# A change to a kernel

A Trainium2 kernel in raw Bass. Each change is traced through the code before it is run; then its result is given, and at the end why.

## The reference

~~~python
import numpy as np
import jax
import jax.numpy as jnp
def _softmax(x, axis=-1):
    return jax.nn.softmax(x, axis=axis)
def _gelu(x):
    return jax.nn.gelu(x, approximate=True)
def _silu(x):
    return jax.nn.silu(x)
def _sigmoid(x):
    return jax.nn.sigmoid(x)
def _layernorm(x, axis=-1, eps=1e-05):
    m = jnp.mean(x, axis=axis, keepdims=True)
    v = jnp.var(x, axis=axis, keepdims=True)
    return (x - m) / jnp.sqrt(v + eps)
def _scatter_add(tgt, idx, src, axis=0):
    return tgt.at[idx].add(src)
def _segment_sum(src, seg, n):
    return jax.ops.segment_sum(src, seg, n)
kernel_name = 'mk_macaron_d1_jaxref_r8_598669'
def setup_inputs(seed: int=0):
    np.random.seed(seed)
    _w = jnp.asarray
    def _L0_attn_setup():
        import jax, jax.numpy as jnp
        import numpy as np
        B_SZ, L, H, P = (4, 512, 128, 128)
        R_MIN, R_MAX, MAX_PHASE = (0.0, 1.0, 6.28)
        key = jax.random.key(seed)
        ks = jax.random.split(key, 8)
        inputs = jax.random.normal(ks[0], (B_SZ, L, H), dtype=jnp.float32)
        u1 = jax.random.uniform(ks[1], (P,))
        nu = -0.5 * jnp.log(u1 * (R_MAX ** 2 - R_MIN ** 2) + R_MIN ** 2)
        nu_log = jnp.log(nu)
        u2 = jax.random.uniform(ks[2], (P,))
        theta_log = jnp.log(MAX_PHASE * u2)
        B_re = jax.random.normal(ks[3], (P, H)) * jnp.sqrt(0.5 / P)
        B_im = jax.random.normal(ks[4], (P, H)) * jnp.sqrt(0.5 / P)
        C_re = jax.random.normal(ks[5], (H, P)) * jnp.sqrt(1.0 / H)
        C_im = jax.random.normal(ks[6], (H, P)) * jnp.sqrt(1.0 / H)
        D = jax.random.normal(ks[7], (H,))
        diag_lambda = jnp.exp(-jnp.exp(nu_log) + 1j * jnp.exp(theta_log))
        gamma_log = jnp.log(jnp.sqrt(1.0 - jnp.abs(diag_lambda) ** 2))
        return {'inputs': inputs, 'nu_log': nu_log.astype(jnp.float32), 'theta_log': theta_log.astype(jnp.float32), 'B_re': B_re.astype(jnp.float32), 'B_im': B_im.astype(jnp.float32), 'C_re': C_re.astype(jnp.float32), 'C_im': C_im.astype(jnp.float32), 'D': D.astype(jnp.float32), 'gamma_log': gamma_log.astype(jnp.float32)}
    _L0_attn_in = _L0_attn_setup()
    def _L0_ffn_setup():
        import jax, jax.numpy as jnp
        import numpy as np
        DIM = 128
        HIDDEN = 512
        N_EXPERTS = 8
        K = 2
        TEMP = 1.0
        def _expert_ffn(xf, wa, ba, wb, bb):
            h = xf @ wa.T + ba
            h1, h2 = jnp.split(h, 2, axis=-1)
            h = jax.nn.silu(h1) * h2
            return h @ wb.T + bb
        key = jax.random.key(seed)
        ks = jax.random.split(key, 7)
        s = 0.02
        x = jax.random.normal(ks[0], (4, 256, DIM), dtype=jnp.float32)
        router_w = jax.random.normal(ks[1], (N_EXPERTS, DIM), dtype=jnp.float32) * s
        router_b = jnp.zeros((N_EXPERTS,), dtype=jnp.float32)
        w1 = jax.random.normal(ks[2], (N_EXPERTS, 2 * HIDDEN, DIM), dtype=jnp.float32) * s
        b1 = jnp.zeros((N_EXPERTS, 2 * HIDDEN), dtype=jnp.float32)
        w2 = jax.random.normal(ks[3], (N_EXPERTS, DIM, HIDDEN), dtype=jnp.float32) * s
        b2 = jnp.zeros((N_EXPERTS, DIM), dtype=jnp.float32)
        return {'x': x, 'router_w': router_w, 'router_b': router_b, 'w1': w1, 'b1': b1, 'w2': w2, 'b2': b2}
    _L0_ffn_in = _L0_ffn_setup()
    _d = {'L0_attn_inputs': _L0_attn_in['inputs'], 'L0_attn_nu_log': _L0_attn_in['nu_log'], 'L0_attn_theta_log': _L0_attn_in['theta_log'], 'L0_attn_B_re': _L0_attn_in['B_re'], 'L0_attn_B_im': _L0_attn_in['B_im'], 'L0_attn_C_re': _L0_attn_in['C_re'], 'L0_attn_C_im': _L0_attn_in['C_im'], 'L0_attn_D': _L0_attn_in['D'], 'L0_attn_gamma_log': _L0_attn_in['gamma_log'], 'L0_ffn_router_w': _L0_ffn_in['router_w'], 'L0_ffn_router_b': _L0_ffn_in['router_b'], 'L0_ffn_w1': _L0_ffn_in['w1'], 'L0_ffn_b1': _L0_ffn_in['b1'], 'L0_ffn_w2': _L0_ffn_in['w2'], 'L0_ffn_b2': _L0_ffn_in['b2']}
    _x0 = _d['L0_attn_inputs']
    _d['L0_attn_inputs'] = jax.random.normal(jax.random.fold_in(jax.random.key(seed), 1), (4, 1024, 128), dtype=_x0.dtype)
    del _x0
    return _d
def reference(L0_attn_inputs, L0_attn_nu_log, L0_attn_theta_log, L0_attn_B_re, L0_attn_B_im, L0_attn_C_re, L0_attn_C_im, L0_attn_D, L0_attn_gamma_log, L0_ffn_router_w, L0_ffn_router_b, L0_ffn_w1, L0_ffn_b1, L0_ffn_w2, L0_ffn_b2):
    def _L0_attn_ref(inputs, nu_log, theta_log, B_re, B_im, C_re, C_im, D, gamma_log):
        import jax, jax.numpy as jnp
        import numpy as np
        B_SZ, L, H, P = (4, 512, 128, 128)
        R_MIN, R_MAX, MAX_PHASE = (0.0, 1.0, 6.28)
        batch_size, input_length, _ = inputs.shape
        Lambda = jnp.exp(-jnp.exp(nu_log) + 1j * jnp.exp(theta_log))
        Bmat = B_re + 1j * B_im
        Cmat = C_re + 1j * C_im
        gamma = jnp.exp(gamma_log)
        B_norm = Bmat * gamma[:, None]
        def apply_step(elem_i, elem_j):
            a_i, bu_i = elem_i
            a_j, bu_j = elem_j
            return (a_j * a_i, a_j * bu_i + bu_j)
        Ls = jnp.broadcast_to(Lambda, (batch_size, input_length, Lambda.shape[0]))
        Bu = jnp.einsum('ph,blh->blp', B_norm, inputs.astype(B_norm.dtype))
        _, xs = jax.lax.associative_scan(apply_step, (Ls, Bu), axis=1)
        Cx = jnp.einsum('hp,blp->blh', Cmat, xs).real
        Du = D * inputs
        return Cx + Du
    def _L0_ffn_ref(x, router_w, router_b, w1, b1, w2, b2):
        import jax, jax.numpy as jnp
        import numpy as np
        DIM = 128
        HIDDEN = 512
        N_EXPERTS = 8
        K = 2
        TEMP = 1.0
        def _expert_ffn(xf, wa, ba, wb, bb):
            h = xf @ wa.T + ba
            h1, h2 = jnp.split(h, 2, axis=-1)
            h = jax.nn.silu(h1) * h2
            return h @ wb.T + bb
        b, t, d = x.shape
        logits = (x @ router_w.T + router_b) / TEMP
        topk_val, topk_idx = jax.lax.top_k(logits, K)
        weights = jax.nn.softmax(topk_val, axis=-1)
        xf = x.reshape(-1, d)
        outs = jax.vmap(_expert_ffn, in_axes=(None, 0, 0, 0, 0))(xf, w1, b1, w2, b2)
        outs = jnp.transpose(outs, (1, 0, 2))
        idx = topk_idx.reshape(-1, K)
        gathered = jnp.take_along_axis(outs, idx[:, :, None], axis=1)
        combined = (gathered * weights.reshape(-1, K, 1)).sum(axis=1)
        return combined.reshape(b, t, d)
    x = L0_attn_inputs
    x = x + 0.5 * _L0_ffn_ref(_layernorm(x, axis=-1), L0_ffn_router_w, L0_ffn_router_b, L0_ffn_w1, L0_ffn_b1, L0_ffn_w2, L0_ffn_b2)
    x = x + _L0_attn_ref(_layernorm(x, axis=-1), L0_attn_nu_log, L0_attn_theta_log, L0_attn_B_re, L0_attn_B_im, L0_attn_C_re, L0_attn_C_im, L0_attn_D, L0_attn_gamma_log)
    x = x + 0.5 * _L0_ffn_ref(_layernorm(x, axis=-1), L0_ffn_router_w, L0_ffn_router_b, L0_ffn_w1, L0_ffn_b1, L0_ffn_w2, L0_ffn_b2)
    return x
_drawn_inputs = setup_inputs
def setup_inputs(seed=0):
    import zlib
    import numpy as np
    out = dict(_drawn_inputs(seed))
    spreads = {'L0_ffn_router_b': (0.0, 0.355), 'L0_ffn_b1': (0.0, 0.8), 'L0_ffn_b2': (0.0, 0.1)}
    factors = {'L0_ffn_w1': 8.0, 'L0_ffn_w2': 8.0}
    for name, (base, spread) in spreads.items():
        noise = np.random.default_rng([zlib.crc32(name.encode()), seed]).standard_normal(out[name].shape)
        drawn = base * np.exp(spread * noise) if base else spread * noise
        out[name] = jnp.asarray(drawn.astype(out[name].dtype))
    for name, factor in factors.items():
        out[name] = (out[name] * factor).astype(out[name].dtype)
    return out
~~~

## The kernel

This version passes the check below. Parts that the changes do not touch are left out, as marked.

~~~python
from contextlib import ExitStack
import concourse.bass as bass
from concourse import mybir
FP32 = mybir.dt.float32
FP16 = mybir.dt.float16
I32 = mybir.dt.int32
ACT = mybir.ActivationFunctionType
ALU = mybir.AluOpType
AX = mybir.AxisListType.X
P = 128
BATCH, SEQ = 4, 1024
TOK = BATCH * SEQ
GT = SEQ // P
NE, HID, TOPK = 8, 512, 2
HB = HID // P
SLOT = 256
NTILE = TOPK * TOK // SLOT + NE - 1
REG = TOK + SLOT
ROWW = P + 2
# ... lines 20 to 27 left out
BUFS = 2
STEP = 4
PEEL = 6
H0, H1 = 1, 1 + (NTILE - PEEL) // STEP
REST = PEEL + (H1 - H0) * STEP
HALF = SEQ // 2
CHUNK = 4
NC = SEQ // CHUNK
CQ = GT // CHUNK
TURNS = SEQ.bit_length() - 1
def macaron_block(nc, x, nu_log, theta_log, b_re, b_im, c_re_t, c_im_t, d_vec, gamma_log,
                  router_t, router_b, w1_t, b1_t, w2_t, b2, out):
    ctx = ExitStack()
    with ctx:
        def sb(name, shape, dt=FP32):
# ... lines 43 to 49 stand in the diff
        xn = sb("xn", [P, 2, GT, P])
        xnt = sb("xnt", [P, 3, SEQ])
        rows = sb("rows", [P, TOPK, BATCH, GT, ROWW])
        bn = sb("bn", [P, GT, 6])
        mv = sb("mv", [P, 2, GT, 2])
        newton = sb("newton", [P, 3, 2, GT])
        guess_i = sb("guess_i", [P, 2, GT], I32)
# ... lines 57 to 63 stand in the diff
        w1l = sb("w1l", [P, NE * 2 * HID], FP16)
        w2h = sb("w2h", [P, NE * HB * P], FP16)
        w2l = sb("w2l", [P, NE * HB * P], FP16)
        wst = sb("wst", [P, 2, 2 * HID + HB * P])
        b1g = sb("b1g", [P, NE, 2 * HB])
        bias = sb("bias", [P, STEP, 2 * HB])
        b2p = sb("b2p", [2, NE * P], FP16)
        rwt = sb("rwt", [P, NE])
        rbb = sb("rbb", [P, NE])
        rev_i = sb("rev_i", [P, 2 * NE + NTILE], I32)
        rev_f = sb("rev_f", [P, 2 * NE + NTILE])
        dest_i = sb("dest_i", [P, TOPK, BATCH, GT], I32)
        lg = sb("lg", [P, GT, NE])
# ... lines 77 to 82 left out
        oh = sb("oh", [P, 2, GT, NE], FP16)
        seen = sb("seen", [P, 2, BATCH + 1, NE], FP16)
# ... lines 85 to 89 left out
        slotf = sb("slotf", [P, GT, NE])
        slot1 = sb("slot1", [P, GT])
        slot_i = sb("slot_i", [P, TOPK, 2, BATCH, GT], I32)
        cnt = sb("cnt", [P, NE])
        cnt_i = sb("cnt_i", [P, NE], I32)
        ntile = sb("ntile", [P, NE])
        upto = sb("upto", [P, NE])
        ones8 = sb("ones8", [P, NE])
        unused = sb("unused", [P, 4])
        base8 = sb("base8", [P, NE])
        toff = sb("toff", [P, NTILE])
        tex = sb("tex", [P, NTILE])
        toff_i = sb("toff_i", [P, 2, NTILE], I32)
# ... lines 103 to 112 stand in the diff
        b_pow = sb("b_pow", [P, 2, CHUNK, P])
        bt_pow = sb("bt_pow", [P, 2, CHUNK, P])
        c_pow = sb("c_pow", [P, 2, CHUNK + 1, P])
        k_lag = sb("k_lag", [P, CHUNK, P])
        diag_d = sb("diag_d", [P, P])
        vec = sb("vec", [P, 4])
        lam = sb("lam", [P, 4])
        double = sb("double", [P, TURNS])
        trig = sb("trig", [P, 8, TURNS])
        turns_i = sb("turns_i", [P, TURNS], I32)
        ex = sb("ex", [P, 3, 4])
        ex_i = sb("ex_i", [P, 2, 4], I32)
        radius = sb("radius", [P, 3])
        power = sb("power", [P, 4, CHUNK])
        ctab = sb("ctab", [P, NC])
        stab = sb("stab", [P, NC])
        states = sb("states", [P, 2, 2, NC + 1])
        b2b = yin[0:2, 0, :, :, :].rearrange("p k t d -> p k (t d)")
        b2h = yin[0:2, 1, :, :, :].rearrange("p k t d -> p k (t d)").bitcast(FP16)
        ge_hi, ge_lo = [b[:, :, :].rearrange("p j s -> p (j s)")[:, 0:NTILE * NE].rearrange("p (t e) -> p t e", e=NE)
                        for b in (gate, act)]
        gate_flat, act_flat = [b[:, :, :].rearrange("p j s -> p (j s)") for b in (gate, act)]
        rot = [gate_flat[:, i * NC:(i + 1) * NC] for i in range(4)]
        yre, yim = [act_flat[:, i * NC:(i + 1) * NC] for i in range(2)]
        scaled = [b[:, i * P:(i + 1) * P] for b in (gate_flat, act_flat) for i in range(2 * HID // P)]
        acth = sb("acth", [P, BUFS, HB, SLOT], FP16)
        actl = sb("actl", [P, BUFS, HB, SLOT], FP16)
# ... lines 140 to 154 stand in the diff
        s_b1u = sem("s_b1u")
        s_rstd = sem("s_rstd")
        s_xn = sem("s_xn")
        s_tr = sem("s_tr")
        s_xnt = sem("s_xnt")
        s_hi = sem("s_hi")
        s_low = sem("s_low")
        s_ypair = sem("s_ypair")
        s_logit = sem("s_logit")
        s_lg = sem("s_lg")
        s_dif = sem("s_dif")
        s_edif = sem("s_edif")
        s_oh = sem("s_oh")
        s_rank = sem("s_rank")
        s_slot = sem("s_slot")
        s_sent = sem("s_sent")
        s_cnt = sem("s_cnt")
        s_tab = sem("s_tab")
# ... lines 173 to 180 stand in the diff
        s_gate = [sem(f"s_gate{j}") for j in range(HB)]
        s_act = [sem(f"s_act{j}") for j in range(HB)]
        s_acth = [sem(f"s_acth{i}") for i in range(2)]
        s_actl = [sem(f"s_actl{i}") for i in range(2)]
        s_down = sem("s_down")
        s_yout = sem("s_yout")
        s_ygo = sem("s_ygo")
        s_xgo = sem("s_xgo")
        s_ysent = [sem(f"s_ysent{i}") for i in range(STEP)]
        s_yin = [[sem(f"s_yin{i}_{k}") for k in range(TOPK)] for i in range(2)]
        s_x1 = sem("s_x1")
        s_x1_pool = sem("s_x1_pool")
        s_row = sem("s_row")
# ... lines 194 to 208 left out
        def xnt_of(n):
            kind, f, g = order[n]
            return g % 2 if kind == "lru" else 2
        def sent_before(f, tile):
            count = lambda n: (n - tile % STEP + STEP - 1) // STEP
            return f * count(NTILE) + count(tile)
# ... lines 215 to 218 left out
        def wait(eng, semaphore, value):
            if not (isinstance(value, int) and value <= 0):
                eng.wait_ge(semaphore, value)
        def expert_tiles(eng, f, tile):
            def peeled(t):
                tile(t, t, lambda u: f * NTILE + t + u, lambda u, each: each * sent_before(f, t + u))
            for t in range(PEEL):
                peeled(t)
            with eng.Fori(H0, H1) as h:
# ... lines 228 to 232 left out
                for t in range(PEEL, PEEL + STEP):
                    tile(t, value(STEP, t - STEP), lambda u: value(STEP, f * NTILE + t + u - STEP),
                         lambda u, each: value(each, each * (sent_before(f, t + u) - 1)))
            for t in range(REST, NTILE):
# ... lines 237 to 239 left out
        def _(sp):
# ... lines 241 to 244 left out
            for g in range(BATCH):
                for c in range(2):
                    ts = slice(c * GT // 2, (c + 1) * GT // 2)
                    sp.dma_start(xres[:, g, ts, :], x[g].rearrange("(p t) d -> p t d", p=P)[:, ts, :])\
                        .then_inc(s_xin[g], 16)
                if g == 0:
                    for dst, src in small:
                        sp.dma_start(dst, src).then_inc(s_small, 16)
            for e in range(NE):
                if e >= 2:
                    sp.wait_ge(s_wl, 2 * (e - 1))
                sp.dma_start(wst[:, e % 2, 0:2 * HID], w1_t[:, e, :]).then_inc(s_w[e % 2], 16)
                sp.dma_start(wst[:, e % 2, 2 * HID:], w2_t[:, e, :]).then_inc(s_w[e % 2], 16)
            for f in range(2):
                sp.wait_ge(s_tab, f + 1)
# ... lines 260 to 278 stand in the diff
                        .then_inc(s_bias[t % STEP], 16)
                sp.wait_ge(s_b1u, 1)
                expert_tiles(sp, f, load)
                for t in range(NTILE - STEP, NTILE):
                    sp.wait_ge(s_ysent[t % STEP], 32 * (sent_before(f, t) + 1))
                for g in range(BATCH):
                    n = f * BATCH + g
                    if n >= 2:
                        sp.wait_ge(*added(n - 2))
                    for k in range(TOPK):
                        sp.dma_start(yin[:, n % 2, k, :, :],
                                     y_dram[f].rearrange("(k b p t) d -> k b p t d", k=TOPK, b=BATCH, p=P)[k, g])\
                            .then_inc(s_yin[n % 2][k], 16)
            for g in range(BATCH):
                sp.wait_ge(*added(BATCH + g))
                sp.dma_start(out[g].rearrange("(p t) d -> p t d", p=P), xres[:, g, :, :]).then_inc(s_out, 16)
            sp.wait_ge(s_out, 16 * BATCH)
        @block.gpsimd
        def _(pool):
            pool.memset(ident[:, :], 0.0).then_inc(s_pool, 1)
            pool.memset(before[:, :], 1.0).then_inc(s_pool, 1)
            pool.iota(rev_i[:, 0:NE], pattern=[[-1, NE]], base=NE, channel_multiplier=0).then_inc(s_pool, 1)
            pool.iota(rev_i[:, NE:2 * NE], pattern=[[REG, NE]], base=0, channel_multiplier=0).then_inc(s_pool, 1)
            pool.iota(rev_i[:, 2 * NE:], pattern=[[1, NTILE]], base=0, channel_multiplier=0).then_inc(s_pool, 1)
            pool.iota(dest_i[:, :, :, :], pattern=[[TOK, TOPK], [SEQ, BATCH], [1, GT]], base=0,
                      channel_multiplier=GT).then_inc(s_pool, 1)
            pool.wait_ge(s_pool, 2)
            pool.affine_select(out=ident[:, :], in_=ident[:, :], compare_op=ALU.not_equal, fill=1.0, base=0,
                               pattern=[[-1, P]], channel_multiplier=1).then_inc(s_pool, 1)
            pool.affine_select(out=before[:, :], in_=before[:, :], compare_op=ALU.is_gt, fill=0.0, base=0,
                               pattern=[[1, P]], channel_multiplier=-1).then_inc(s_pool, 1)
            pool.memset(ones16[:, :], 1.0).then_inc(s_pool, 1)
            for m in range(TURNS):
                ins = pool.memset(double[:, m:m + 1], float(1 << m))
            ins.then_inc(s_pool, 1)
            def send_rows(f, g):
                pool.wait_ge(s_slot, f * BATCH + g + 1)
                for k in range(TOPK):
                    if k > 0:
                        pool.wait_ge(s_row, f * BATCH + g + 1)
# ... lines 319 to 332 stand in the diff
                for r in range(2):
                    pool.indirect_dma_start(
                        out=y_dram[f],
                        out_offset=bass.IndirectOffsetOnAxis(ap=dest[:, t % STEP, r:r + 1], axis=0),
                        in_=yout[:, t % STEP, r, :], in_offset=None, bounds_check=last_row,
                        oob_is_err=False).then_inc(s_ysent[t % STEP], 16)
            def pair_outputs(f, g):
                n = f * BATCH + g
                for k in range(TOPK):
                    pool.wait_ge(s_yin[n % 2][k], 16 * (n // 2 + 1))
                pool.tensor_tensor(yin[:, n % 2, 0, :, :], yin[:, n % 2, 0, :, :], yin[:, n % 2, 1, :, :],
                                   ALU.add).then_inc(s_ypair, 1)
            def add_outputs(f, g):
# ... lines 346 to 349 left out
            for f in range(2):
                for g in range(BATCH):
                    send_rows(f, g)
                take_meta(0, lambda u: f * NTILE + u, lambda u, each: each * sent_before(f, u))
                def tile(t, s, n, dma):
                    if t + 1 < NTILE:
                        take_meta(t + 1, lambda u: n(u + 1), lambda u, each: dma(u + 1, each))
# ... lines 357 to 363 left out
        def _(act_e):
            def normalise(n):
                kind, f, g = order[n]
# ... lines 367 to 377 left out
            def transposed(n):
                kind, f, g = order[n]
                if kind == "ffn" and f * BATCH + g > 0:
                    act_e.wait_ge(s_logit, f * BATCH + g)
                if kind == "lru" and g >= 2:
                    act_e.wait_ge(s_cx, 2 * (g - 1))
                for c in range(2):
                    act_e.wait_ge(s_tr, 2 * n + c + 1)
                    nc.scalar.copy(xnt[:, xnt_of(n), c * HALF:(c + 1) * HALF], t_ps[c][:, :]).then_inc(s_xnt, 1)
            def high_part(f, g):
                n = number["ffn", f, g]
                act_e.wait_ge(s_xn, 2 * n + 2)
                if f > 0:
                    act_e.wait_ge(s_sent, 16 * TOPK * BATCH * GT)
# ... lines 392 to 405 left out
            def weight_high(e):
                act_e.wait_ge(s_w[e % 2], 32 * (e // 2 + 1))
                nc.scalar.mul(w1h[:, e * 2 * HID:(e + 1) * 2 * HID], wst[:, e % 2, 0:2 * HID], WS).then_inc(s_wh, 1)
                nc.scalar.mul(w2h[:, e * HB * P:(e + 1) * HB * P], wst[:, e % 2, 2 * HID:], WS).then_inc(s_wh, 1)
# ... lines 410 to 423 left out
            nc.scalar.mul(b2h[:, 1, 0:NE * P], b2h[:, 0, 0:NE * P], ident[0:2, 0:1]).then_inc(s_b2, 1)
            def gates(t, j, n):
                act_e.wait_ge(s_up[j], n(1))
                nc.scalar.activation(gate[:, j, :], up_ps[j][:, 0:SLOT], ACT.Silu, scale=1.0 / WS,
                                     bias=bias[:, t % STEP, j:j + 1]).then_inc(s_gate[j], 1)
            def act_high(t, half, n):
                act_e.wait_ge(s_act[2 * half + 1], n(1))
                if half == 0:
                    wait(act_e, s_down, n(1 - BUFS))
                nc.scalar.copy(acth[:, t % BUFS, 2 * half:2 * half + 2, :],
                               act[:, 2 * half:2 * half + 2, :]).then_inc(s_acth[half], 1)
            def weighted(t, n, dma):
                act_e.wait_ge(s_dest, n(1))
                wait(act_e, s_ysent[t % STEP], dma(0, 32))
                act_e.wait_ge(s_down, n(1))
                for r in range(2):
                    ins = nc.scalar.mul(yout[:, t % STEP, r, :], y_ps[t % BUFS][:, r * P:(r + 1) * P],
                                        weight[:, t % STEP, r:r + 1])
                ins.then_inc(s_yout, 1)
            def tile(t, s, n, dma):
                act_e.wait_ge(s_bias[t % STEP], dma(STEP, 16))
# ... lines 445 to 450 left out
                if t >= 1:
                    weighted(t - 1, lambda u: n(u - 1), lambda u, each: dma(u - 1, each))
            for f in range(2):
# ... lines 454 to 473 left out
                t = NTILE - 1
                weighted(t, lambda u: f * NTILE + t + u, lambda u, each: each * sent_before(f, t + u))
        @block.vector
        def _(dve):
            count = [0]
            def link(ins):
                count[0] += 1
                ins.then_inc(s_chain, 1)
                dve.wait_ge(s_chain, count[0])
            V = nc.vector
            def over_e(a):
                return a.unsqueeze(2).to_broadcast([P, GT, NE])
            def over_t(a):
                return a.unsqueeze(1).to_broadcast([P, GT, NE])
            V.memset(ones8[:, :], 1.0).then_inc(s_ones, 1)
            V.memset(seen[:, :, 0, :], 0.0)
# ... lines 490 to 496 stand in the diff
                    ins = V.tensor_copy(rows[:, k, g, :, P:P + 1],
                                        dest_i[:, k, g, :].unsqueeze(2))
            link(ins)
            def measure(n):
                kind, f, g = order[n]
                for t in range(GT):
                    ins = V.bn_stats(bn[:, t, :], xres[:, g, t, :])
                link(ins)
                for t in range(GT):
                    ins = V.bn_aggr(mv[:, n % 2, t, :], bn[:, t, :])
                link(ins)
            def scales(n, count):
# ... lines 509 to 552 left out
            def weights_and_slots(f, g):
# ... lines 554 to 558 left out
                for k in range(TOPK):
                    link(V.tensor_copy(rows[:, k, g, :, P + 1:P + 2], wk[:, k, :].unsqueeze(2)))
# ... lines 561 to 570 left out
            def tile_table(f):
                dve.wait_ge(s_cnt, f + 1)
                link(V.tensor_copy(cnt[:, :], rank_ps[:, 128:128 + NE]))
                link(V.tensor_scalar(cnt_i[:, :], cnt[:, :], float(SLOT - 1), None, ALU.add))
                link(V.tensor_scalar(cnt_i[:, :], cnt_i[:, :], SLOT.bit_length() - 1, None, ALU.logical_shift_right))
# ... lines 576 to 579 left out
                def grid(a):
                    return a.unsqueeze(1).to_broadcast([P, NTILE, NE])
                link(V.tensor_tensor(ge_hi[:, :, :], tiles.unsqueeze(2).to_broadcast([P, NTILE, NE]),
# ... lines 583 to 585 left out
                link(V.tensor_tensor(ge_lo[:, :, :], tiles.unsqueeze(2).to_broadcast([P, NTILE, NE]),
                                     grid(ntile[:, :]), ALU.is_ge))
                link(V.tensor_tensor(ge_lo[:, :, :], ge_lo[:, :, :], ge_hi[:, :, :], ALU.subtract))
                link(V.scalar_tensor_tensor(base8[:, :], ntile[:, :], -float(SLOT), rev_f[:, NE:2 * NE],
# ... lines 590 to 592 left out
                link(V.scalar_tensor_tensor(toff[:, :], tiles, float(SLOT), toff[:, :], ALU.mult, ALU.add))
                unused = ge_hi[:, :, NE - 1]
                link(V.scalar_tensor_tensor(ge_lo[:, :, 0], tiles, -float(SLOT), unused, ALU.mult, ALU.mult))
                link(V.scalar_tensor_tensor(ge_lo[:, :, 0], unused, float(NE * REG), ge_lo[:, :, 0],
# ... lines 597 to 600 left out
            def weight_low(e):
                for i, (hi, lo, a, b) in enumerate(((w1h, w1l, 0, 2 * HID), (w2h, w2l, 2 * HID, 2 * HID + HB * P))):
# ... lines 603 to 626 left out
            angle, turns, half, square, sine, cosine, c_all, s_all = [trig[:, i, :] for i in range(8)]
            def magnitudes():
# ... lines 629 to 633 left out
                V.tensor_scalar(diag_d[:, :], ident[:, :], vec[:, 3:4], None, ALU.mult)
# ... lines 635 to 638 left out
            def turns_of_angle():
                dve.wait_ge(s_pool, 10)
# ... lines 641 to 645 left out
                link(V.tensor_scalar(half, angle, 0.5, None, ALU.mult))
                link(V.tensor_tensor(square, half, half, ALU.mult))
# ... lines 648 to 663 left out
                link(V.tensor_tensor(sine, sine, half, ALU.mult))
# ... lines 665 to 750 left out
            V.tensor_scalar(b1g[:, :, HB:2 * HB], b1g[:, :, HB:2 * HB], WS, None, ALU.mult).then_inc(s_b1u, 1)
# ... lines 752 to 754 left out
                row_parts(0, g)
                choose(0, g)
                if g > 0:
                    weight_low(2 * g - 2)
                weights_and_slots(0, g)
                if g > 0:
                    weight_low(2 * g - 1)
            tile_table(0)
            for e in (NE - 2, NE - 1):
                weight_low(e)
            dve.wait_ge(s_b2, 3)
            link(V.tensor_tensor(b2b[:, 0, :], b2b[:, 1, :], b2h[:, 0, 0:NE * P], ALU.subtract))
            V.scalar_tensor_tensor(b2p[:, :], b2b[:, 0, :], ident[0:2, 1:2], b2h[:, 1, 0:NE * P],
# ... lines 768 to 777 stand in the diff
                V.scalar_tensor_tensor(act[:, j, :], up_ps[j][:, SLOT:], bias[:, t % STEP, HB + j:HB + j + 1],
                                       gate[:, j, :], ALU.add, ALU.mult).then_inc(s_act[j], 1)
            def act_low(t, half, n):
                dve.wait_ge(s_acth[half], n(1))
                h2 = slice(2 * half, 2 * half + 2)
# ... lines 783 to 796 stand in the diff
                    power_matrices()
                    turn_tables()
                    for g in range(2):
                        add_outputs(0, g)
                        statistics(number["lru", 0, g])
                    add_outputs(0, 2)
                    measure(number["lru", 0, 2])
                    recurrence(0)
                    for g in range(BATCH):
                        ffn = number["ffn", 1, g]
                        add_recurrence(g)
                        measure(ffn)
                        scales(ffn, 2 if g + 2 < BATCH else 1)
                        if 0 < g < BATCH - 1:
                            weights_and_slots(1, g - 1)
                        if g + 1 < BATCH:
                            recurrence(g + 1)
                        if g == 0:
                            add_outputs(0, 3)
                            measure(number["lru", 0, 3])
                        row_parts(1, g)
                        choose(1, g)
# ... lines 819 to 825 stand in the diff
                for k in range(TOPK):
                    dve.wait_ge(s_yin[n % 2][k], 16 * (n // 2 + 1))
                    ins = V.tensor_tensor(xres[:, g, :, :], xres[:, g, :, :], yin[:, n % 2, k, :, :], ALU.add)
                    if k < TOPK - 1:
                        link(ins)
                ins.then_inc(s_x1, 1)
        @block.tensor
        def _(pe):
            T = nc.tensor
            def transpose_rows(n):
                for c in range(2):
                    pe.wait_ge(s_xn, 2 * n + c + 1)
                    if n >= 1:
                        pe.wait_ge(s_xnt, 2 * (n - 1) + c + 1)
                    for j in range(4):
                        ins = T.transpose(t_ps[c][:, j * P:(j + 1) * P], xn[:, n % 2, 4 * c + j, :], ident[:, :])
                    ins.then_inc(s_tr, 1)
            def logits(f, g):
# ... lines 844 to 847 left out
                for t in range(GT):
                    ins = T.matmul(logit_ps[:, t * NE:(t + 1) * NE], xnt[:, 2, t * P:(t + 1) * P], rwt[:, :],
                                   start=True, stop=True)
                ins.then_inc(s_logit, 1)
            def rank(f, g):
                q = f * BATCH + g
                pe.wait_ge(s_oh, q + 1)
                if q >= 1:
                    pe.wait_ge(s_slot, q)
                ranks = rank_ps[:, 0:GT * NE].rearrange("p (t e) -> p t e", e=NE)
                T.matmul(ranks, before[:, :], oh[:, q % 2, :, :], start=True, stop=False)
                for t in range(GT - 1):
                    m = GT - 1 - t
                    T.matmul(ranks[:, t + 1:, :], ones16[:, :],
                             oh[:, q % 2, t, :].unsqueeze(1).to_broadcast([P, m, NE]), start=False, stop=False)
                T.matmul(ranks, ones16[:, :], seen[:, f, g, :].unsqueeze(1).to_broadcast([P, GT, NE]),
                         start=False, stop=True).then_inc(s_rank, 1)
                if g == BATCH - 1:
                    pe.wait_ge(s_lg, q + 1)
# ... lines 867 to 873 stand in the diff
                logits(0, g)
                if g + 1 < BATCH:
                    transpose_rows(g + 1)
                rank(0, g)
            def lru_matrices():
                pe.wait_ge(s_bpow, 1)
                pe.wait_ge(s_yout, NTILE)
                for i in range(2):
                    for k in range(CHUNK):
                        ins = T.transpose(y_ps[i][:, k * P:(k + 1) * P], b_pow[:, i, k, :], ident[:, :])
                    ins.then_inc(s_btr, 1)
                for k in range(CHUNK):
                    o = up_ps[3][:, k * P:(k + 1) * P]
                    if k == 0:
                        T.matmul(o, ident[:, :], diag_d[:, :], start=True, stop=False)
                    T.matmul(o, b_pow[:, 0, 0, :], c_pow[:, 0, k, :], start=(k > 0), stop=False)
                    ins = T.matmul(o, b_pow[:, 1, 0, :], c_pow[:, 1, k, :], start=False, stop=True)
                ins.then_inc(s_btr, 1)
            def bu(g):
# ... lines 893 to 897 left out
                for i in range(2):
                    for j in range(CHUNK):
                        ins = T.matmul(up_ps[i][:, 0:NC], bt_pow[:, i, CHUNK - 1 - j, :], tokens[:, j, :, :],
                                       start=(j == 0), stop=(j == CHUNK - 1))
                ins.then_inc(s_bu, 1)
            def cx(g, from_tokens):
# ... lines 904 to 907 left out
                for q in range(CQ):
                    for j in range(CHUNK):
                        o = y_ps[q][:, j * P:(j + 1) * P]
                        if from_tokens:
                            for i in range(j + 1):
                                t = q * CHUNK + i
                                T.matmul(o, xnt[:, g % 2, t * P:(t + 1) * P], k_lag[:, j - i, :],
                                         start=(j == 0 and i == 0), stop=False)
                        else:
                            for i in range(2):
                                ins = T.matmul(o, states[:, g % 2, i, q:q + CQ * (P - 1) + 1:CQ],
                                               c_pow[:, i, j + 1, :], start=False,
# ... lines 920 to 949 stand in the diff
                bias_at = pe.snap(e_reg * P)
                pe.wait_ge(s_actl[1], n(1))
                for r in range(2):
                    o = y_ps[t % BUFS][:, r * P:(r + 1) * P]
                    rs = slice(r * P, (r + 1) * P)
                    T.matmul(o, ones16[0:2, :], b2p[:, bass.ds(bias_at, P)], start=True, stop=False)
                    for c in range(HB):
                        T.matmul(o, acth[:, t % BUFS, c, rs], w2h[:, bass.ds(at[c], P)], start=False, stop=False)
                        T.matmul(o, acth[:, t % BUFS, c, rs], w2l[:, bass.ds(at[c], P)], start=False, stop=False)
                        ins = T.matmul(o, actl[:, t % BUFS, c, rs], w2h[:, bass.ds(at[c], P)], start=False,
# ... lines 960 to 971 stand in the diff
                kept.clear()
                kept[t] = True
                kept["expert"] = e_reg
            for f in range(2):
                b = f * NTILE
                if f > 0:
                    lru_matrices()
                    transpose_rows(number["lru", 0, 0])
                    pe.wait_ge(s_bt, 2)
                    bu(0)
                    transpose_rows(number["lru", 0, 1])
                    pe.wait_ge(s_bt, 3)
                    cx(0, True)
                    cx(0, False)
                    for g in range(BATCH):
                        if g + 1 < BATCH:
                            bu(g + 1)
                            cx(g + 1, True)
                        transpose_rows(number["ffn", 1, g])
                        logits(1, g)
                        if g + 2 < BATCH:
                            transpose_rows(number["lru", 0, g + 2])
                        if g + 1 < BATCH:
                            cx(g + 1, False)
                        rank(1, g)
                else:
# ... lines 998 to 1004 stand in the diff
                        kept.clear()
                    tile(f, t, s, n, dma, kept)
                expert_tiles(pe, f, run)
                down(expert_of(f, NTILE - 1), NTILE - 1, lambda u: b + NTILE - 1 + u)
def _laid_out(inputs):
    import numpy as np
    a = {k.replace("L0_", ""): np.asarray(v) for k, v in inputs.items()}
    col = lambda v: v.reshape(P, 1)
    row = lambda v: v.reshape(-1)
    return [
        ("x", a["attn_inputs"]), ("nu_log", col(a["attn_nu_log"])), ("theta_log", col(a["attn_theta_log"])),
        ("b_re", a["attn_B_re"]), ("b_im", a["attn_B_im"]),
        ("c_re_t", a["attn_C_re"].T), ("c_im_t", a["attn_C_im"].T),
        ("d_vec", col(a["attn_D"])), ("gamma_log", col(a["attn_gamma_log"])),
        ("router_t", a["ffn_router_w"].T), ("router_b", row(a["ffn_router_b"])),
        ("w1_t", a["ffn_w1"].transpose(2, 0, 1)),
        ("b1_t", a["ffn_b1"].reshape(NE, 2 * HB, P).transpose(2, 0, 1)),
        ("w2_t", a["ffn_w2"].reshape(NE, P, HB, P).transpose(3, 0, 2, 1).reshape(P, NE, HB * P)),
        ("b2", row(a["ffn_b2"])),
    ]
def kernel(**inputs):
# ... lines 1026 to 1031 left out
    for name, a in _laid_out(inputs):
        a = np.ascontiguousarray(a)
        arrays[f"in_{name}"] = a
        args.append(nc.dram_tensor(f"in_{name}", a.shape, mb.dt.from_np(a.dtype), kind="ExternalInput").ap())
    args.append(nc.dram_tensor("out_0", (BATCH, SEQ, P), mb.dt.float32, kind="ExternalOutput").ap())
# ... lines 1037 to 1039 left out
~~~

## The check

Each version is built for the chip and then run in the instruction-level simulator with its race detector on. The run must end, and the outputs must be finite and agree with the reference within bounds. A version can fail by a data race, a semaphore race, a deadlock, NaN or inf, wrong values, a read of memory that it has not written, or a refusal by the build. The simulator fills memory that was never written with NaN and refuses most reads of bytes that still belong to an earlier tile.

## Change 1, to the kernel above

~~~diff
--- before.py
+++ after.py
@@ -43,7 +43,7 @@
             return ctx.enter_context(nc.sbuf_tensor(name, shape, dt))
         def sem(name):
             return ctx.enter_context(nc.semaphore(name))
-        rows_dram = [nc.dram_tensor(f"rows{f}", [NE * REG + SLOT, ROWW], FP32, kind="Internal").ap() for f in range(2)]
+        rows_dram = [nc.dram_tensor(f"rows{f}", [NE * REG + SLOT, 2 * ROWW], FP16, kind="Internal").ap() for f in range(2)]
         y_dram = [nc.dram_tensor(f"y{f}", [TOPK * TOK, P], FP32, kind="Internal").ap() for f in range(2)]
         xres = sb("xres", [P, BATCH, GT, P])
         yin = sb("yin", [P, 2, TOPK, GT, P])
@@ -57,7 +57,6 @@
         rstd = sb("rstd", [P, 2, GT])
         shift = sb("shift", [P, 2, GT])
         ident = sb("ident", [P, P])
-        ident16 = sb("ident16", [P, P], FP16)
         before = sb("before", [P, P], FP16)
         ones16 = sb("ones16", [P, P], FP16)
         w1h = sb("w1h", [P, NE * 2 * HID], FP16)
@@ -103,10 +102,10 @@
         tex_i = sb("tex_i", [P, 2, NTILE], I32)
         pad_i = sb("pad_i", [P, 2, NE], I32)
         padrow = sb("padrow", [P, 2, ROWW])
-        xt = sb("xt", [P, STEP, 2, ROWW])
+        meta = sb("meta", [P, STEP, 2, 2])
         dest = sb("dest", [P, STEP, 2], I32)
         weight = sb("weight", [P, STEP, 2])
-        xt_t = sb("xt_t", [P, BUFS, 2, SLOT], FP16)
+        xt_t = sb("xt_t", [P, STEP, 2, SLOT], FP16)
         gate = sb("gate", [P, HB, SLOT])
         act = sb("act", [P, HB, SLOT])
         yout = sb("yout", [P, STEP, 2, P])
@@ -140,15 +139,15 @@
         bank = [ctx.enter_context(nc.psum_tensor(f"bank{i}", [P, 512], FP32)) for i in range(8)]
         up_ps, y_ps, t_ps = bank[0:4], bank[4:6], bank[6:8]
         rows16 = rows[:, :, :, :, 0:P].bitcast(FP16)
-        xt16 = xt[:, :, :, 0:P].bitcast(FP16)
+        sent_rows = rows[:, :, :, :, :].bitcast(FP16)
+        pad_rows = padrow[:, :, :].bitcast(FP16)
+        meta16 = meta[:, :, :, :].bitcast(FP16)
         logit_ps, rank_ps = bank[2], bank[3]
-        t16 = [t[:, :].bitcast(FP16) for t in t_ps]
         s_xin = [sem(f"s_xin{g}") for g in range(BATCH)]
         s_small = sem("s_small")
         s_w = [sem(f"s_w{i}") for i in range(2)]
         s_pool = sem("s_pool")
         s_b2 = sem("s_b2")
-        s_const = sem("s_const")
         s_ones = sem("s_ones")
         s_wh = sem("s_wh")
         s_wl = sem("s_wl")
@@ -173,8 +172,7 @@
         s_pad = sem("s_pad")
         s_chain = sem("s_chain")
         s_xt = [sem(f"s_xt{i}") for i in range(STEP)]
-        s_t = sem("s_t")
-        s_xtt = sem("s_xtt")
+        s_meta = [sem(f"s_meta{i}") for i in range(STEP)]
         s_dest = sem("s_dest")
         s_bias = [sem(f"s_bias{i}") for i in range(STEP)]
         s_up = [sem(f"s_up{j}") for j in range(HB)]
@@ -260,19 +258,21 @@
                 for e in range(NE):
                     row0 = sp.value_load(pad_i[0:1, f, e:e + 1], min_val=0, max_val=NE * REG - SLOT)
                     sp.dma_start(rows_dram[f][bass.ds(row0, SLOT), :].rearrange("(p r) w -> p r w", r=2),
-                                 padrow[:, :, :]).then_inc(s_pad, 16)
+                                 pad_rows).then_inc(s_pad, 16)
                 sp.dma_start(rows_dram[f][NE * REG:NE * REG + SLOT, :].rearrange("(p r) w -> p r w", r=2),
-                             padrow[:, :, :]).then_inc(s_pad, 16)
+                             pad_rows).then_inc(s_pad, 16)
                 def load(t, s, n, dma):
                     row0 = sp.value_load(toff_i[0:1, f, bass.ds(s, 1)], min_val=0, max_val=NE * REG)
                     if t == 0:
                         sp.wait_ge(s_pad, 16 * (NE + 1) * (f + 1))
                         sp.wait_ge(s_sent, 16 * TOPK * BATCH * GT * (f + 1))
-                    wait(sp, s_t, n(1 - STEP))
+                    wait(sp, s_up[HB - 1], n(1 - STEP))
+                    sp.dma_start_transpose(xt_t[:, t % STEP, :, :], rows_dram[f][bass.ds(row0, SLOT), 0:2 * P])\
+                        .then_inc(s_xt[t % STEP], 16)
                     wait(sp, s_dest, n(1 - STEP))
-                    sp.dma_start(xt[:, t % STEP, :, :],
-                                 rows_dram[f][bass.ds(row0, SLOT), :].rearrange("(p r) w -> p r w", r=2))\
-                        .then_inc(s_xt[t % STEP], 16)
+                    sp.dma_start(meta16[:, t % STEP, :, :],
+                                 rows_dram[f][bass.ds(row0, SLOT), 2 * P:].rearrange("(r p) w -> p r w", p=P))\
+                        .then_inc(s_meta[t % STEP], 16)
                     expert = sp.value_load(tex_i[0:1, f, bass.ds(s, 1)], min_val=0, max_val=NE - 1)
                     wait(sp, s_act[HB - 1], n(1 - STEP))
                     sp.dma_start(bias[:, t % STEP, :].unsqueeze(1), b1g[:, bass.ds(expert, 1), :])\
@@ -319,14 +319,14 @@
                     for t in range(GT):
                         pool.indirect_dma_start(
                             out=rows_dram[f], out_offset=bass.IndirectOffsetOnAxis(ap=slot_i[:, k, f, g, t:t + 1], axis=0),
-                            in_=rows[:, k, g, t, :], in_offset=None).then_inc(s_sent, 16)
+                            in_=sent_rows[:, k, g, t, :], in_offset=None).then_inc(s_sent, 16)
             last_row = pool.to_reg(TOPK * TOK - 1)
             def take_meta(t, n, dma):
-                pool.wait_ge(s_xt[t % STEP], dma(STEP, 16))
+                pool.wait_ge(s_meta[t % STEP], dma(STEP, 16))
                 wait(pool, s_ysent[t % STEP], dma(0, 32))
                 pool.sem_inc(s_xgo, 1)
-                pool.tensor_copy(dest[:, t % STEP, :], xt[:, t % STEP, :, P])
-                pool.tensor_copy(weight[:, t % STEP, :], xt[:, t % STEP, :, P + 1]).then_inc(s_dest, 1)
+                pool.tensor_copy(dest[:, t % STEP, :], meta[:, t % STEP, :, 0])
+                pool.tensor_copy(weight[:, t % STEP, :], meta[:, t % STEP, :, 1]).then_inc(s_dest, 1)
             def send_y(f, t, n):
                 pool.wait_ge(s_yout, n(1))
                 pool.sem_inc(s_ygo, 1)
@@ -490,7 +490,6 @@
             link(V.memset(padrow[:, :, :], 0.0))
             link(V.memset(padrow[:, :, P:P + 1], float(OUTSIDE)))
             dve.wait_ge(s_pool, 9)
-            V.tensor_copy(ident16[:, :], ident[:, :]).then_inc(s_const, 1)
             link(V.tensor_copy(rev_f[:, :], rev_i[:, :]))
             for k in range(TOPK):
                 for g in range(BATCH):
@@ -768,10 +767,6 @@
                                    ALU.mult, ALU.add).then_inc(s_b2, 1)
             magnitudes()
             turns_of_angle()
-            def take_tile(t, n):
-                dve.wait_ge(s_t, n(1))
-                V.tensor_copy(xt_t[:, t % BUFS, :, :].rearrange("p a s -> p (a s)"),
-                              t16[t % BUFS][:, 0:2 * SLOT]).then_inc(s_xtt, 1)
             def activate(t, j, n):
                 wait(dve, s_actl[j // 2], n(0))
                 dve.wait_ge(s_gate[j], n(1))
@@ -783,14 +778,10 @@
                 V.tensor_tensor(actl[:, t % BUFS, h2, :], act[:, h2, :], acth[:, t % BUFS, h2, :],
                                 ALU.subtract).then_inc(s_actl[half], 1)
             def tile(t, s, n, dma):
-                if 0 < t < NTILE - 1:
-                    take_tile(t + 1, lambda u: n(u + 1))
                 for j in range(3):
                     activate(t, j, n)
                 act_low(t, 0, n)
                 activate(t, 3, n)
-                if t == 0:
-                    take_tile(t + 1, lambda u: n(u + 1))
                 act_low(t, 1, n)
             for f in range(2):
                 if f > 0:
@@ -819,7 +810,6 @@
                         if g >= BATCH - 2:
                             weights_and_slots(1, g)
                     tile_table(1)
-                take_tile(0, lambda u: f * NTILE + u)
                 expert_tiles(dve, f, tile)
             for g in range(BATCH):
                 n = BATCH + g
@@ -867,7 +857,7 @@
                     pe.wait_ge(s_slot, q + 1)
                     T.matmul(rank_ps[:, 128:128 + NE], ones16[:, :], seen[:, f, BATCH, :],
                              start=True, stop=True).then_inc(s_cnt, 1)
-            pe.wait_ge(s_const, 1)
+            pe.wait_ge(s_pool, 9)
             transpose_rows(0)
             pe.wait_ge(s_small, 16 * 12)
             for g in range(BATCH):
@@ -920,30 +910,22 @@
                                                stop=(j == CHUNK - 1 and i == 1))
                     if not from_tokens:
                         ins.then_inc(s_cx, 1)
-            def transpose_tile(t, n, landed):
-                pe.wait_ge(s_xt[t % STEP], landed)
-                for a in range(2):
-                    for r in range(2):
-                        ins = T.transpose(t16[t % BUFS][:, (2 * a + r) * P:(2 * a + r + 1) * P],
-                                          xt16[:, t % STEP, r, a * P:(a + 1) * P], ident16[:, :])
-                ins.then_inc(s_t, 1)
             def expert_of(f, s):
                 return nc.values_load(tex_i[0:1, f, bass.ds(s, 1)], engines=[mybir.EngineType.PE], min_val=0,
                                       max_val=NE - 1,
                                       skip_runtime_bounds_check_because="VectorE made the table's experts: "
                                       "0 .. NE, and at most NE - 1")
-            def up(e_reg, t, n):
+            def up(e_reg, t, n, landed):
+                pe.wait_ge(s_xt[t % STEP], landed)
                 for j in range(HB):
                     for half in range(2):
                         at = pe.snap(e_reg * (2 * HID) + (half * HID + j * P))
-                        if t < 2 and j == 0 and half == 0:
-                            pe.wait_ge(s_xtt, n(1))
                         if half == 0:
                             wait(pe, s_act[j], n(0))
                         o = up_ps[j][:, half * SLOT:(half + 1) * SLOT]
-                        T.matmul(o, w1h[:, bass.ds(at, P)], xt_t[:, t % BUFS, 0, :], start=True, stop=False)
-                        T.matmul(o, w1h[:, bass.ds(at, P)], xt_t[:, t % BUFS, 1, :], start=False, stop=False)
-                        ins = T.matmul(o, w1l[:, bass.ds(at, P)], xt_t[:, t % BUFS, 0, :], start=False, stop=True)
+                        T.matmul(o, w1h[:, bass.ds(at, P)], xt_t[:, t % STEP, 0, :], start=True, stop=False)
+                        T.matmul(o, w1h[:, bass.ds(at, P)], xt_t[:, t % STEP, 1, :], start=False, stop=False)
+                        ins = T.matmul(o, w1l[:, bass.ds(at, P)], xt_t[:, t % STEP, 0, :], start=False, stop=True)
                     ins.then_inc(s_up[j], 1)
             def down(e_reg, t, n):
                 at = [pe.snap(e_reg * (HB * P) + c * P) for c in range(HB)]
@@ -960,12 +942,8 @@
                                        stop=(c == HB - 1))
                 ins.then_inc(s_down, 1)
             def tile(f, t, s, n, dma, kept):
-                if 0 < t < NTILE - 1:
-                    transpose_tile(t + 1, lambda u: n(u + 1), dma(1 + STEP, 16))
                 e_reg = expert_of(f, s)
-                up(e_reg, t, n)
-                if t == 0:
-                    transpose_tile(t + 1, lambda u: n(u + 1), dma(1 + STEP, 16))
+                up(e_reg, t, n, dma(STEP, 16))
                 if t >= 1:
                     last = kept["expert"] if t - 1 in kept else expert_of(f, s - 1)
                     down(last, t - 1, lambda u: n(u - 1))
@@ -998,7 +976,6 @@
                     pe.wait_ge(s_wl, 2 * NE)
                     pe.wait_ge(s_b2, 4)
                 pe.wait_ge(s_tab, f + 1)
-                transpose_tile(0, lambda u: b + u, 16 * (sent_before(f, 0) + 1))
                 kept = {}
                 def run(t, s, n, dma):
                     if t in (PEEL, REST):
~~~

### Trace

1. The hunks, in order.
- `rows_dram` becomes `[NE * REG + SLOT, 2 * ROWW]` FP16, which is 260 elements and still 520 bytes a row.
- `ident16` goes.
- `xt` is replaced by `meta` `[P, STEP, 2, 2]`; `xt_t` grows from BUFS to STEP slots.
- FP16 views `sent_rows`, `pad_rows` and `meta16` appear; `xt16`, `t16` and `s_const` go.
- `s_t` and `s_xtt` go; `s_meta[4]` appears.
- SP: the pad DMAs use the view; `load` issues a transposing DMA into `xt_t` and a small DMA into `meta16`.
- Pool: the row scatter uses `sent_rows`; `take_meta` waits on `s_meta` and reads `meta`.
- Vector: the `ident16` copy and `take_tile` go.
- Tensor: `s_const` becomes `s_pool` 9; `transpose_tile` goes; `up` waits on `s_xt` and reads `xt_t[:, t % STEP]`.

2. Shapes. ROWW = 130, so `2 * ROWW` = 260. `sent_rows[:, k, g, t, :]` has 260 FP16 elements and matches one DRAM row. The scatter index counts rows on axis 0, and the row pitch stays 520 bytes. `pad_rows` is [128, 2, 260], against 256 rows split as (p r). The transpose source is [256, 256] FP16 and the destination is [128, 2, 256]. The meta source is columns 256 to 259, four FP16, and `meta16[:, t % STEP, :, :]` is [128, 2, 4]. All agree.

3. Is the slot order still consistent? Formerly partition p, lane r held row 2p+r, and column `(2 * a + r) * P + p` came from that row. Now a straight transpose gives column s = row s, with a the high or low half of the columns. `down` takes `acth[:, t % BUFS, c, rs]`, with rs starting at r*128, so output partition p, half r is row r*128+p. The meta load uses `"(r p) w -> p r w"`, so `dest[p, r]` and `weight[p, r]` also come from row r*128+p. The pairing holds, for example p=5, r=1: row 133 on both sides. Only the assignment of rows to lanes changes.

4. Do high and low halves land right? Old code put columns `a * P` to `(a + 1) * P` of `xt16` in half a. With 256 source columns folded into [128, 2], element c = a*128+p goes to partition p, half a. `up` multiplies half 0 by `w1h`, half 1 by `w1h`, and half 0 by `w1l`, as before. The fold follows the destination's shape; the Trainium skill does not state the call's convention for a three-dimensional destination, and (a p) is the only natural reading.

5. Is the transpose legal? By the Trainium skill's DMA page, a plain transpose must come from SP or ACT, write SBUF, use a 2-byte type and a partition dimension that is a multiple of 16, and be 32-byte aligned in SBUF. SP issues it, FP16 is 2 bytes, and 256 and 128 are multiples of 16. Slots of `xt_t` are 1024 bytes apart. The tensor's own base is set by the allocator, which the printed lines do not show. No accumulation is requested. The source pitch of 520 bytes is on the DRAM side, and the page's alignment rule is for SBUF.

6. The same page warns that two transposing streams corrupt each other. The printed transposes all come from SP; Pool's indirect DMAs are copies without transpose. One stream, so the warning does not apply.

7. Slot reuse of `xt_t`. SP waits `s_up[HB - 1]` to reach n(1 - STEP) = t-3 in f=0. At t=4 that is 1, so tile 0's last up matmul is complete. At t=20 it is 17, which includes tile 16. At t=38 it is 35, tile 34 included. The TensorEngine page says matmuls complete in program order, so the last matmul of `s_up[3]` covers all reads of that slot.

8. The second pass: NTILE = 39, so f=1, t=0 uses slot 0, whose last tile in f=0 was 36. The wait is n(-3) = 36, which covers only tiles 0 to 35. Is tile 36 still being read? Before `load` of f=1, SP runs `for t in range(NTILE - STEP, NTILE)` and waits on `s_ysent` for tiles 35 to 38. Each such send follows `s_yout`, which follows `s_down`, which follows that tile's up. The gap is closed.

9. `s_xt` counts. `dma(STEP, 16)` is 16 * `sent_before(f, t + 4)`. For t=0, f=0: count(4) = (4-0+3)//4 = 1, so 16. For t=5: (9-1+3)//4 = 2, so 32. For f=1, t=0: count(39) = 42//4 = 10 plus 1, so 176; slot 0 had 10 tiles in f=0 (0, 4 to 36). For t=38, f=0, slot 2: (42-2+3)//4 = 10, and tiles 2, 6 to 38 number 10. Each slot has its own semaphore, and the next transpose into it waits for `s_up`, which follows the PE wait. No two fills of one semaphore overlap.

10. `s_meta` follows the same counts. Its next fill waits `s_dest` at n(1 - STEP), after the pool copies of tile t-4. In f=1 the `s_ysent` waits of step 8 cover the offset. The meta copy reads columns 0 and 1 as FP32, which are bytes of old columns P and P+1. Writers: the DMA only, awaited by `take_meta`.

11. Deadlock? SP now waits for up(t-4) before issuing tile t. up(t-4) needs its own transpose and `s_act` of t-5, whose bias loads SP has issued. Then `s_dest` for t-4 needs meta t-4 and `s_ysent` of t-8, and `s_act` for t-4 needs bias t-4. All lie behind in SP's order. Pool's `take_meta(t + 1)` needs its own meta load and otherwise only work of tile t and earlier. No cycle.

12. What ordering did `s_xtt` and `s_const` carry besides? In f=0 PE waits `s_wl`, `s_b2` 4 and `s_tab` before tile 0, so bank 3 (`rank_ps`) has been read and `gate`/`act` aliases in `tile_table` are done. In f=1 `s_tab` 2 comes after `recurrence`, `add_recurrence` and the chained table work. `up_ps[j]` keeps its `s_act[j]` wait. `t_ps` is now written only by `transpose_rows` in the printed lines, guarded by `s_xnt`.

13. `pe.wait_ge(s_pool, 9)`: increments are ident 1, before 2, four iotas 6, two selects 8, `ones16` 9, `double` 10. Completed `ident` is count 7. Vector waits on the same value. GpSimd's queue is FIFO by the skill, so count 9 includes it, and the fp32 `transpose_rows` needs only `ident`.

14. First reads: `load` at t=0 waits `s_pad` 16*9 and `s_sent` 16*64 per pass, so the transpose sees pad and rows written. Every byte of a slot is written by its transpose. Space: `xt` 4160 and `ident16` 256 leave, 64 and 2048 arrive, so SBUF use falls.

15. Does an FP16 view of fp32 bits create NaN? The low half of a weight may look like an FP16 NaN, and a destination with low five bits set, such as 4127, has low half 0x7C00. These columns 256 to 259 are only copied, FP16 to FP16, never cast or computed, and the transpose stops at column 256. Values are read again as FP32. Whether the simulator inspects copied bit patterns is not shown, so this remains a risk without a finding.

16. No fault is found. The riskiest access is the transpose into a reused `xt_t` slot, closed by `wait(sp, s_up[HB - 1], n(1 - STEP))` and across passes by the `s_ysent` waits. The remaining doubts are the transposing call's build rules and the bit patterns of step 15. The forecast is a pass.

Verdict before the run: it passes the check (chance of passing: 70 in 100).

### Result

The version produced NaN or inf.

~~~text
NonfiniteError: rows has 3 nan elements, 0.009014423076923078%
~~~

## Trying a fix

The message prints no line, but 3 / 0.00009014423 is 33280 = 128 * 260: one `sent_rows[:, k, g, t, :]` read by Pool's scatter as FP16. Column P + 1 is an fp32 weight; its low half holds arbitrary mantissa bits, and about one in 32 such halves is an FP16 NaN, so 3 of 128 fits. Step 15 left this open, and its 4127 is wrong: that low half is 0xF800, finite. The `sent_rows` view over all of `rows` set it off. Mixed rows must move as FP32, where finite FP16 pairs stay finite, with FP16 only for the transpose's columns. `meta16` repeats the slip; the pad DMAs follow the DRAM type. Restoring FP32 `rows_dram` needs one DRAM view, whereas keeping it FP16 needs views at the scatter, pad and meta DMAs.

~~~diff
--- before.py
+++ after.py
@@ -44,5 +44,6 @@
         def sem(name):
             return ctx.enter_context(nc.semaphore(name))
-        rows_dram = [nc.dram_tensor(f"rows{f}", [NE * REG + SLOT, 2 * ROWW], FP16, kind="Internal").ap() for f in range(2)]
+        rows_dram = [nc.dram_tensor(f"rows{f}", [NE * REG + SLOT, ROWW], FP32, kind="Internal").ap() for f in range(2)]
+        halves_dram = [r.bitcast(FP16) for r in rows_dram]
         y_dram = [nc.dram_tensor(f"y{f}", [TOPK * TOK, P], FP32, kind="Internal").ap() for f in range(2)]
         xres = sb("xres", [P, BATCH, GT, P])
@@ -140,7 +141,4 @@
         up_ps, y_ps, t_ps = bank[0:4], bank[4:6], bank[6:8]
         rows16 = rows[:, :, :, :, 0:P].bitcast(FP16)
-        sent_rows = rows[:, :, :, :, :].bitcast(FP16)
-        pad_rows = padrow[:, :, :].bitcast(FP16)
-        meta16 = meta[:, :, :, :].bitcast(FP16)
         logit_ps, rank_ps = bank[2], bank[3]
         s_xin = [sem(f"s_xin{g}") for g in range(BATCH)]
@@ -259,7 +257,7 @@
                     row0 = sp.value_load(pad_i[0:1, f, e:e + 1], min_val=0, max_val=NE * REG - SLOT)
                     sp.dma_start(rows_dram[f][bass.ds(row0, SLOT), :].rearrange("(p r) w -> p r w", r=2),
-                                 pad_rows).then_inc(s_pad, 16)
+                                 padrow[:, :, :]).then_inc(s_pad, 16)
                 sp.dma_start(rows_dram[f][NE * REG:NE * REG + SLOT, :].rearrange("(p r) w -> p r w", r=2),
-                             pad_rows).then_inc(s_pad, 16)
+                             padrow[:, :, :]).then_inc(s_pad, 16)
                 def load(t, s, n, dma):
                     row0 = sp.value_load(toff_i[0:1, f, bass.ds(s, 1)], min_val=0, max_val=NE * REG)
@@ -268,9 +266,9 @@
                         sp.wait_ge(s_sent, 16 * TOPK * BATCH * GT * (f + 1))
                     wait(sp, s_up[HB - 1], n(1 - STEP))
-                    sp.dma_start_transpose(xt_t[:, t % STEP, :, :], rows_dram[f][bass.ds(row0, SLOT), 0:2 * P])\
+                    sp.dma_start_transpose(xt_t[:, t % STEP, :, :], halves_dram[f][bass.ds(row0, SLOT), 0:2 * P])\
                         .then_inc(s_xt[t % STEP], 16)
                     wait(sp, s_dest, n(1 - STEP))
-                    sp.dma_start(meta16[:, t % STEP, :, :],
-                                 rows_dram[f][bass.ds(row0, SLOT), 2 * P:].rearrange("(r p) w -> p r w", p=P))\
+                    sp.dma_start(meta[:, t % STEP, :, :],
+                                 rows_dram[f][bass.ds(row0, SLOT), P:].rearrange("(r p) w -> p r w", p=P))\
                         .then_inc(s_meta[t % STEP], 16)
                     expert = sp.value_load(tex_i[0:1, f, bass.ds(s, 1)], min_val=0, max_val=NE - 1)
@@ -320,5 +318,5 @@
                         pool.indirect_dma_start(
                             out=rows_dram[f], out_offset=bass.IndirectOffsetOnAxis(ap=slot_i[:, k, f, g, t:t + 1], axis=0),
-                            in_=sent_rows[:, k, g, t, :], in_offset=None).then_inc(s_sent, 16)
+                            in_=rows[:, k, g, t, :], in_offset=None).then_inc(s_sent, 16)
             last_row = pool.to_reg(TOPK * TOK - 1)
             def take_meta(t, n, dma):
~~~

Scatter, pads and meta move as FP32, so no weight is read as FP16 halves; the transpose still sees 256 FP16 columns at the 520-byte pitch. Counts and space are unchanged. The new risk is the FP16 view of a DRAM tensor, since the kernel shows bitcasts only on SBUF and PSUM. The stopped run may also hide a fold of the transpose other than (a p). Passing is more likely than not. Chance of passing: 70 in 100.

The patched version passed the check.

The pass confirms the typing diagnosis and, in the simulator, the DRAM view and the transpose's (a p) fold; the patched version was not run on a chip. The program sends the same bytes as before, so the patch only quiets the check. It gives up only the FP16 declaration of `rows_dram` and three views. "Mixed rows must move as FP32" holds at most for this check: a same-type copy keeps the bits. The `meta` and pad hunks were not tested alone.

## Why change 1 failed

The rule is the check's: a version fails by "NaN or inf", and the message shows the simulator applying it to an operand under the type of its view, since `rows` itself is declared FP32. Before the change the same bytes went as FP32, which is a NaN only if the upper FP16 already is one. The Trainium skill's DMA page describes a plain copy as moving bytes, with a cast, float32r destinations apart, only between different dtypes, so only the checker objects.

The trace in hindsight. Step 15 leaned on "These columns 256 to 259 are only copied, FP16 to FP16, never cast or computed". That sentence is true, but it does not exempt a copy; the step left the matter as "a risk without a finding" and the forecast stayed a pass. Counting patterns would not have shown whether the check inspects copied values, but it would have shown how much hung on that: 2046 of 65536 are FP16 NaNs, about 4 expected in 128 weights, so a NaN is close to certain within the first few scatters.

The destination column was the wrong suspect altogether: bit 10 of the low half stays 0 for every destination below 8192, and the upper half's FP16 exponent bits are at most 10001, so neither half can be an FP16 NaN or inf.

Step 2 compared only shapes and pitches and never asked what the FP32 columns hold under the FP16 name. Step 10 has the same omission for `meta16`, which would carry the same halves later; no run reached it. Step 16 named the reused `xt_t` slot as the riskiest access, but the waits of steps 7 and 8 do close it; the fault lay in the scatter, before any tile was loaded.

To carry over. When a change bitcasts a buffer holding FP32 words to FP16, even only for a byte copy, check every column under the new type: about one in 32 arbitrary low mantissa halves reads as NaN in a checker that tests finiteness by the operand's dtype.
